# A change to a kernel

A Trainium2 kernel in raw Bass. Each change is traced through the code before it is run; then its result is given, and at the end why.

## The inputs

From the reference program:

~~~python
kernel_name = 'mk_decoder_preln_d1_seqx_r4_b667c4'
~~~

The reference program's inputs, by name, type and shape:

~~~text
x: float32 [4, 512, 256]
ctx_1024: float32 [4, 1601, 256]
L0_attn_Wz_f: float32 [256, 256]
L0_attn_bz_f: float32 [256]
L0_attn_Wh_f: float32 [256, 256]
L0_attn_bh_f: float32 [256]
L0_attn_Wz_b: float32 [256, 256]
L0_attn_bz_b: float32 [256]
L0_attn_Wh_b: float32 [256, 256]
L0_attn_bh_b: float32 [256]
L0_attn_W_out: float32 [512, 256]
L0_attn_b_out: float32 [256]
L0_xattn_Wq: float32 [256, 256]
L0_xattn_Wk: float32 [256, 256]
L0_xattn_Wv: float32 [256, 256]
L0_ffn_Wq: float32 [256, 512]
L0_ffn_bq: float32 [512]
L0_ffn_bn_gamma: float32 [64]
L0_ffn_bn_beta: float32 [64]
L0_ffn_sub_key0: float32 [32, 32]
L0_ffn_sub_key1: float32 [32, 32]
L0_ffn_expert_down: float32 [256, 256]
L0_ffn_expert_up: float32 [256, 256]
~~~

## The kernel

This version passes the check below. Parts that the changes do not touch are left out, as marked.

~~~python
import concourse.bass as bass
from concourse import mybir
from contextlib import ExitStack
F32 = mybir.dt.float32
F32R = mybir.dt.float32r
ALU = mybir.AluOpType
ACT = mybir.ActivationFunctionType
AX = mybir.AxisListType
P = 128
BATCH, SEQ, D = 4, 512, 256
TOKENS = BATCH * SEQ
TPB = SEQ // P
TILES = TOKENS // P
DC = D // P
CTX = 1601
CT = -(-CTX // P)
# ... lines 17 to 20 left out
LN_EPS = BN_EPS = 1e-5
# ... lines 22 to 27 left out
class Stage:
    def __init__(self, nc, ctx, name):
        self.nc, self.ctx, self.name = nc, ctx, name
    def sb(self, name, shape, dt=F32):
        return self.ctx.enter_context(self.nc.sbuf_tensor(f"{self.name}_{name}", shape, dt))
    def ps(self, name, shape, dt=F32):
        return self.ctx.enter_context(self.nc.psum_tensor(f"{self.name}_{name}", shape, dt))
    def sem(self, name):
        return self.ctx.enter_context(self.nc.semaphore(f"{self.name}_{name}"))
def context_pieces(d, keep, b):
    par = b % 2
    th, tl, ch, cl, raw = (keep[n] for n in ("cTh", "cTl", "cNh", "cNl", "raw"))
    out = []
    for k in range(DC):
        for a in range(0, CTX, SEQ):
            e = min(a + SEQ, CTX)
            out.append((d["ctxT"][b, k * P:(k + 1) * P, a:e], lambda s, n=e - a: raw[:, s, 0:n],
                        th[par][:, k, a:e], tl[par][:, k, a:e]))
    for t in range(0, CT - 1, 2):
        out.append((d["ctx"][b, t * P:(t + 2) * P, :].rearrange("(t p) d -> p t d", p=P),
                    lambda s: raw[:, s].rearrange("p (t d) -> p t d", d=D), ch[par][:, t:t + 2], cl[par][:, t:t + 2]))
    out.append((d["ctx"][b, (CT - 1) * P:CTX, :], lambda s: raw[0:CLAST, s, 0:D],
                ch[par][0:CLAST, CT - 1], cl[par][0:CLAST, CT - 1]))
    return out
def split_products(pe, out, pairs):
    n = len(pairs)
    for i, ((lh, ll), (rh, rl)) in enumerate(pairs):
        pe.matmul(out, lh, rh, start=(i == 0), stop=False)
        pe.matmul(out, lh, rl, start=False, stop=False)
        last = pe.matmul(out, ll, rh, start=False, stop=(i == n - 1))
    return last
def rstd_head(dve, link, var, ve):
    link(dve.tensor_scalar(ve, var, LN_EPS, None, ALU.add))
def rstd_tail(dve, link, ve, root, y, t, u, rstd):
    link(dve.reciprocal(y, root))
    link(dve.tensor_tensor(t, y, y, ALU.mult))
    link(dve.scalar_tensor_tensor(out=u, in0=t, scalar=-0.5, in1=ve, op0=ALU.mult, op1=ALU.mult))
    return dve.scalar_tensor_tensor(out=rstd, in0=u, scalar=1.5, in1=y, op0=ALU.add, op1=ALU.mult)
def stage_gru(nc, keep, d):
    x_all, ident, mv2 = keep["x"], keep["ident"], keep["mv2"]
    Mh, Ml, WvTh, WvTl = keep["Mh"], keep["Ml"], keep["WvTh"], keep["WvTl"]
    q0h, q0l = keep["qT0"]
    with ExitStack() as ctx:
        st = Stage(nc, ctx, "gru")
        w = st.sb("w", [P, 4, DC, D])
        wh = st.sb("wh", [P, 4, DC, D], F32R)
        wl = st.sb("wl", [P, 4, DC, D], F32R)
        wout = st.sb("wout", [P, 2 * DC, D])
        wa = st.sb("wa", [P, 2, DC, D])
        wvT = st.sb("wvT", [P, DC, D])
        bias = st.sb("bias", [P, 4, DC])
        nbias = st.sb("nbias", [P, 4, DC])
        bout = st.sb("bout", [P, D])
        stats = st.sb("stats", [P, TILES, 6])
        mv1 = st.sb("mv1", [P, TILES, 2])
        stats2 = st.sb("stats2", [P, TILES, 6])
        ve, root, y0, t0, u0, rstd = (st.sb(n, [P, TILES]) for n in ("ve", "root", "y0", "t0", "u0", "rstd"))
        xn = st.sb("xn", [P, 2, TPB, D])
        xTh = st.sb("xTh", [P, 2, DC, SEQ], F32R)
        xTl = st.sb("xTl", [P, 2, DC, SEQ], F32R)
        z, c, sg, r, g = (st.sb(n, [P, 2, SEQ]) for n in ("z", "c", "sg", "r", "g"))
# ... lines 89 to 108 left out
        pieces = context_pieces(d, keep, 0)
# ... lines 110 to 114 left out
        with nc.Block() as block:
            @block.sync
            def _(sp):
                for b in range(BATCH):
                    sp.dma_start(x_all[:, b * TPB:(b + 1) * TPB, :],
                                 d["x"][b].rearrange("(t p) d -> p t d", p=P)).then_inc(ld_x[b], 16)
                sp.dma_start(wout[:], d["W_out"].rearrange("(k p) n -> p k n", p=P)).then_inc(ld_wout, 16)
                for n, (src, raw, _, _) in enumerate(pieces):
                    if n >= RAW:
                        sp.wait_ge(piece_lo, n - RAW + 1)
                    sp.dma_start(raw(n % RAW), src).then_inc(ld_piece[n % RAW], 16)
            @block.gpsimd
            def _(pool):
                pool.memset(ident[:], 0.0).then_inc(ident_set, 1)
                pool.wait_ge(ident_set, 1)
                pool.affine_select(out=ident[:], in_=ident[:], compare_op=ALU.not_equal, fill=1.0, base=0,
                                   pattern=[[-1, P]], channel_multiplier=1).then_inc(ident_ready, 1)
                for m in range(4):
                    pool.wait_ge(wh_ready, m + 1)
                    pool.tensor_tensor(wl[:, m], w[:, m], wh[:, m].bitcast(F32), ALU.subtract).then_inc(wl_ready, 1)
                for m in (keep["cTh"][0], keep["cTl"][0]):
                    pool.memset(m[:, :, CTX:CPAD].bitcast(F32), 0.0).then_inc(pad_set, 1)
                pool.wait_ge(pad_set, 2)
                pool.wait_ge(ld_small, 32)
                for b in range(BATCH):
                    for u in range(UNITS):
                        n = b * UNITS + u
                        for i in pieces_at(n):
                            pool.wait_ge(piece_hi, i + 1)
                            _, raw, hi, lo = pieces[i]
                            pool.tensor_tensor(lo, raw(i % RAW), hi.bitcast(F32), ALU.subtract).then_inc(piece_lo, 1)
                        pool.wait_ge(gates, 3 * n + 1)
                        pool.wait_ge(g_ready, n + 1)
                        pool.tensor_tensor(z[:, u % 2], z[:, u % 2], g[:, u % 2], ALU.mult).then_inc(zg_ready, 1)
                        if u == 1:
                            pool.wait_ge(xn_ready, b + 1)
                            xb = x_all[:, b * TPB:(b + 1) * TPB, :]
                            pool.tensor_tensor(xb, xb, bout[:].unsqueeze(1).broadcast_to([P, TPB, D]),
                                               ALU.add).then_inc(xb_ready, 1)
            @block.scalar
            def _(act):
# ... lines 156 to 163 left out
                act.activation(root[:, 0:TPB], ve[:, 0:TPB], ACT.Sqrt).then_inc(root_ready, 1)
# ... lines 165 to 168 left out
                act.activation(root[:, TPB:TILES], ve[:, TPB:TILES], ACT.Sqrt).then_inc(root_ready, 1)
# ... lines 170 to 183 left out
                for b in range(BATCH):
                    for u in range(UNITS):
                        n, way, ch = b * UNITS + u, u // DC, u % DC
                        for i in pieces_at(n):
                            act.wait_ge(ld_piece[i % RAW], 16 * (i // RAW + 1))
                            _, raw, hi, _ = pieces[i]
# ... lines 190 to 206 left out
                act.activation(root[:, 0:TPB], ve[:, 0:TPB], ACT.Sqrt).then_inc(root_ready, 1)
# ... lines 208 to 213 left out
            @block.vector
            def _(dve):
                chained = [0]
                def link(ins):
                    chained[0] += 1
                    ins.then_inc(dve_chain, 1)
                    dve.wait_ge(dve_chain, chained[0])
                def moments(tiles, out, stat):
                    for t in tiles:
                        last = dve.bn_stats(stat[:, t], x_all[:, t])
                    link(last)
                    for t in tiles:
                        last = dve.bn_aggr(out[:, t], stat[:, t])
                    link(last)
                def normalise(b):
                    if b >= 2:
                        dve.wait_ge(xT_mm, b - 1)
                    for t in range(TPB):
                        i = b * TPB + t
                        last = dve.tensor_scalar(xn[:, b % 2, t], x_all[:, i], mv1[:, i, 0:1], rstd[:, i:i + 1],
# ... lines 234 to 244 left out
                for n, (a, e) in enumerate(groups):
# ... lines 246 to 248 left out
                    dve.tensor_scalar(ve[:, a:e], mv1[:, a:e, 1], LN_EPS, None, ALU.add).then_inc(ve_ready, 1)
                    dve.wait_ge(ve_ready, n + 1)
                for n, (a, e) in enumerate(groups):
                    dve.wait_ge(root_ready, n + 1)
                    link(rstd_tail(dve, link, ve[:, a:e], root[:, a:e], y0[:, a:e], t0[:, a:e], u0[:, a:e],
# ... lines 254 to 262 left out
                def scan(b, u):
# ... lines 264 to 268 left out
                    keepg, add = c[:, u % 2], z[:, u % 2]
                    if u >= DC:
                        keepg, add = c[:, u % 2, ::-1], z[:, u % 2, ::-1]
                    dve.tensor_tensor_scan(hT[:, b % 2, u], keepg, add, 0.0, ALU.mult, ALU.add).then_inc(h_ready, 1)
                def residual(b):
                    dve.wait_ge(xb_ready, b + 1)
                    xb = x_all[:, b * TPB:(b + 1) * TPB, :]
                    if b < BATCH - 1:
                        for n in range(2):
                            dve.wait_ge(out_mm, TPB * b + 2 * (n + 1))
                            last = dve.tensor_tensor(xb[:, 2 * n:2 * n + 2], pO[:, n], xb[:, 2 * n:2 * n + 2], ALU.add)
                    else:
                        for t in range(TPB):
                            dve.wait_ge(out_mm, TPB * b + t + 1)
                            last = dve.tensor_tensor(xb[:, t], last_bank(t), xb[:, t], ALU.add)
# ... lines 284 to 287 left out
                for b in range(BATCH):
                    for u in range(UNITS):
# ... lines 290 to 292 left out
                        dve.tensor_scalar(r[:, u % 2], hp, bias[:, 2 * way + 1, ch:ch + 1], 0.0,
                                          ALU.add, ALU.max).then_inc(relu_ready, 1)
# ... lines 295 to 297 left out
                        dve.scalar_tensor_tensor(out=g[:, u % 2], in0=sg[:, u % 2], scalar=0.5, in1=r[:, u % 2],
                                                 op0=ALU.min, op1=ALU.add).then_inc(g_ready, 1)
# ... lines 300 to 305 left out
                        if u == 0 and b >= 2:
                            residual(b - 2)
                            if b == 2:
                                dve.tensor_scalar(ve[:, 0:TPB], mv2[:, 0:TPB, 1], LN_EPS, None, ALU.add)\
# ... lines 310 to 314 left out
                link(rstd_tail(dve, link, ve[:, 0:TPB], root[:, 0:TPB], y0[:, 0:TPB], t0[:, 0:TPB], u0[:, 0:TPB],
                               rstd[:, 0:TPB]))
                dve.wait_ge(xT_mm, BATCH - 1)
                for t in range(TPB):
                    last = dve.tensor_scalar(xn[:, 0, t], x_all[:, t], mv2[:, t, 0:1], rstd[:, t:t + 1],
# ... lines 320 to 328 left out
            @block.tensor
            def _(pe):
# ... lines 331 to 402 left out
def stage_attention(nc, keep, d):
    x_all, ident, mv2, mv3 = keep["x"], keep["ident"], keep["mv2"], keep["mv3"]
    Mh, Ml, WvTh, WvTl = keep["Mh"], keep["Ml"], keep["WvTh"], keep["WvTl"]
    cTh, cTl, cNh, cNl = keep["cTh"], keep["cTl"], keep["cNh"], keep["cNl"]
    xT, qT0 = keep["xT0"], keep["qT0"]
    KB = -(-CPAD // SEQ)
    RING = 3
    GROUPS = [range(i, min(i + 4, CT)) for i in range(0, CT, 4)]
    NG = len(GROUPS)
# ... lines 412 to 435 left out
    with ExitStack() as ctx:
        st = Stage(nc, ctx, "att")
        ve, root, y0, t0, u0, rstd = (st.sb(n, [P, TILES]) for n in ("ve", "root", "y0", "t0", "u0", "rstd"))
# ... lines 439 to 460 left out
        pieces = [p for b in range(1, BATCH) for p in context_pieces(d, keep, b)]
        for k in range(DC):
            pieces.append((d["fWq"][k * P:(k + 1) * P, :], lambda s: keep["raw"][:, s], keep["wqh"][:, k], keep["wql"][:, k]))
# ... lines 464 to 469 left out
        def half(it, which, n):
# ... lines 471 to 476 left out
            if kind == "P":
                rows = CLAST if GROUPS[i][-1] == CT - 1 else P
                m = len(GROUPS[i])
                return pT[which][0:rows, GROUPS[i][0]:GROUPS[i][0] + m], \
# ... lines 481 to 492 left out
        with nc.Block() as block:
            @block.sync
            def _(sp):
                for n, (src, raw, _, _) in enumerate(pieces):
                    if n >= RAW:
                        sp.wait_ge(piece_lo, n - RAW + 1)
                    sp.dma_start(raw(n % RAW), src).then_inc(ld_piece[n % RAW], 16)
            @block.gpsimd
            def _(pool):
                for m in (cTh[1], cTl[1]):
                    pool.memset(m[:, :, CTX:CPAD].bitcast(F32), 0.0).then_inc(pad_set, 1)
                for g in range(TILES):
                    for i in pieces_at(g):
                        pool.wait_ge(piece_hi, i + 1)
                        b = i // PIECES + 1
                        if 2 <= b < BATCH:
                            pool.wait_ge(value_mm, NG * TPB * (b - 1))
                        _, raw, hi, lo = pieces[i]
                        pool.tensor_tensor(lo, raw(i % RAW), hi.bitcast(F32), ALU.subtract).then_inc(piece_lo, 1)
            @block.scalar
            def _(act):
                act.wait_ge(ve_ready, 1)
                act.activation(root[:, TPB:], ve[:, TPB:], ACT.Sqrt).then_inc(root_ready, 1)
                def high(it):
                    n = place[it]
                    act.wait_ge(bank_full, n + 1)
                    wait_overwrite(act, it)
                    to, bank = half(it, 0, n)
                    act.activation(to, bank, ACT.Copy).then_inc(bank_high, 1)
                def values(g):
                    act.wait_ge(value_mm, NG * (g + 1))
                    act.wait_ge(rinv_ready, g + 1)
                    if g >= 2:
                        act.wait_ge(bank_full, place[("V", g - 2, 0)] + 1)
                    act.activation(val[:, g % 2], pA[:, 0:D], ACT.Copy, scale=rinv[:, g % 2:g % 2 + 1])\
                        .then_inc(val_ready, 1)
                for g in range(TILES + 2):
                    if 0 <= g - 2 < TILES:
                        values(g - 2)
                    for it in SLOTS[g]:
                        if it[0] == "E":
                            act.wait_ge(max_ready, g + 1)
                            if g >= 2:
                                act.wait_ge(bank_full, place[("P", g - 2, NG - 1)] + 1)
                                act.wait_ge(rinv_ready, g - 1)
                            act.activation(prob[:, g % 2], pS[:, 0:CTX], ACT.Exp, bias=nmax[:, g % 2:g % 2 + 1],
                                           scale=ATT_SCALE, accum_out=rowsum[:, g % 2:g % 2 + 1]).then_inc(exp_ready, 1)
                        elif it[0] not in "AO":
                            high(it)
                    if g < TILES:
                        for i in pieces_at(g):
                            act.wait_ge(ld_piece[i % RAW], 16 * (i // RAW + 1))
                            b = i // PIECES + 1
                            if 2 <= b < BATCH:
                                act.wait_ge(value_mm, NG * TPB * (b - 1))
                            _, raw, hi, _ = pieces[i]
                            act.activation(hi, raw(i % RAW), ACT.Copy).then_inc(piece_hi, 1)
                    if g == TILES - 1:
                        act.wait_ge(ve_ready, 2)
                        act.activation(root[:, 0:TPB], ve[:, 0:TPB], ACT.Sqrt).then_inc(root_ready, 1)
            @block.vector
            def _(dve):
                chained = [0]
                def link(ins):
                    chained[0] += 1
                    ins.then_inc(dve_chain, 1)
                    dve.wait_ge(dve_chain, chained[0])
                def inverse_roots(a, e):
                    return rstd_tail(dve, link, ve[:, a:e], root[:, a:e], y0[:, a:e], t0[:, a:e], u0[:, a:e],
                                     rstd[:, a:e])
                def normalise(b):
                    if b >= 2:
                        dve.wait_ge(bank_full, place[("X", b - 1, DC - 1)] + 1)
                    for t in range(TPB):
                        i = (b % BATCH) * TPB + t
                        mv = mv2 if b < BATCH else mv3
                        last = dve.tensor_scalar(xn[:, t], x_all[:, i], mv[:, i, 0:1], rstd[:, i:i + 1],
# ... lines 570 to 577 left out
                def output(g):
                    n = place[("O", g, 0)]
                    dve.wait_ge(bank_full, n + 1)
                    dve.tensor_tensor(x_all[:, g], pR[:, n % RING, 0:D], x_all[:, g], ALU.add).then_inc(bank_free, 1)
                    dve.wait_ge(bank_free, n + 1)
                    link(dve.bn_stats(stats[:, g], x_all[:, g]))
                    dve.bn_aggr(mv3[:, g], stats[:, g]).then_inc(x3_ready, 1)
                def row_max(g):
# ... lines 586 to 589 left out
                    link(last)
                    link(dve.tensor_reduce(tmax[:, h:h + 1], mx[:, h], AX.X, ALU.max))
                    dve.tensor_scalar(nmax[:, h:h + 1], tmax[:, h:h + 1], -ATT_SCALE, None, ALU.mult).then_inc(max_ready, 1)
                for t in range(TILES - TPB, TILES):
                    last = dve.bn_stats(stats[:, t], x_all[:, t])
                link(last)
                for t in range(TILES - TPB, TILES):
                    last = dve.bn_aggr(mv2[:, t], stats[:, t])
                link(last)
                dve.tensor_scalar(ve[:, TPB:], mv2[:, TPB:, 1], LN_EPS, None, ALU.add).then_inc(ve_ready, 1)
                for g in range(TILES + 2):
# ... lines 601 to 613 left out
                    if g == 0:
                        dve.wait_ge(root_ready, 1)
                        link(inverse_roots(TPB, TILES))
                    if g % TPB == 0 and g // TPB + 1 < BATCH:
                        normalise(g // TPB + 1)
                    if g == TPB + 1:
                        dve.wait_ge(x3_ready, TPB)
                        dve.tensor_scalar(ve[:, 0:TPB], mv3[:, 0:TPB, 1], LN_EPS, None, ALU.add).then_inc(ve_ready, 1)
                    if g == TILES - 1:
                        dve.wait_ge(root_ready, 2)
                        link(inverse_roots(0, TPB))
                        normalise(BATCH)
            @block.tensor
            def _(pe):
# ... lines 628 to 641 left out
                def item(it):
                    kind, a, i = it
                    if kind == "A":
# ... lines 645 to 647 left out
                        for kt in GROUPS[i]:
# ... lines 649 to 669 left out
                    elif kind == "P":
                        pe.wait_ge(exp_ready, a + 1)
                        for m, kt in enumerate(GROUPS[i]):
                            rows = CLAST if kt == CT - 1 else P
                            last = pe.transpose(bank[0:rows, m * P:(m + 1) * P], prob[:, a % 2, kt * P:kt * P + rows],
                                                ident[:])
                    elif kind == "V":
                        pe.wait_ge(val_ready, a + 1)
                        for k in range(DC):
                            last = pe.transpose(bank[:, k * P:(k + 1) * P], val[:, a % 2, k * P:(k + 1) * P], ident[:])
                    else:
                        pe.wait_ge(bank_free, place[("V", a, 0)] + 1)
                        last = split_products(pe, bank[:, 0:D], [
                            ((vT[0][:, a % 2, k], vT[1][:, a % 2, k]), (WvTh[:, k], WvTl[:, k])) for k in range(DC)])
                    last.then_inc(bank_full, 1)
                for g in range(TILES + 2):
                    if g < TILES:
                        scores(g)
                    for it in SLOTS[g]:
                        if it[0] != "E":
                            item(it)
def stage_ffn(nc, keep, d):
    x_all, ident, mv3 = keep["x"], keep["ident"], keep["mv3"]
    wqh, wql = keep["wqh"], keep["wql"]
    PER = 2
    GROUPS = TILES // PER
    HALVES = 2 * HEADS
    ROW = KEYS + TOPK
    ABOVE = 8.0
    FIRSTS = EXPERTS // KEYS
    COLS = PER * P
    WEIGH, SUM = 5, 3
    PB = 3
    QS = BATCH * QC
    ES = BATCH * DC
    with ExitStack() as ctx:
        st = Stage(nc, ctx, "ffn")
        down = st.sb("down", [P, DC, D])
        dnh, dnl = (st.sb(n, [P, DC, D], F32R) for n in ("dnh", "dnl"))
        up = st.sb("up", [P, DC, D])
        bq = st.sb("bq", [P, QC])
        affine = st.sb("affine", [P, 2])
        key = st.sb("key", [P, P])
        keysq, keyn, keyT = st.sb("keysq", [P, P]), st.sb("keyn", [P, P]), st.sb("keyT", [P, P])
        k2, kroot, ky, kt, ku, kinv = (st.sb(n, [P, 1]) for n in ("k2", "kroot", "ky", "kt", "ku", "kinv"))
        pair = st.sb("pair", [P, P])
        group_of = st.sb("group_of", [P, 4])
        ve, root, y0, t0, u0, rstd = (st.sb(n, [P, TILES]) for n in ("ve", "root", "y0", "t0", "u0", "rstd"))
        xn = st.sb("xn", [P, 2, TPB, D])
        xTs = [keep["xT0"]] + [[st.sb(f"xT{b}{n}", [P, DC, SEQ], F32R) for n in "hl"] for b in range(1, BATCH)]
        qT = st.sb("qT", [P, QC, TOKENS])
        gT = st.sb("gT", [P, DC, TOKENS])
        stats = st.sb("stats", [P, QS, 6])
        mv, avg = st.sb("mv", [P, 2]), st.sb("avg", [P, 2])
        nmean, diff, bve, broot, by, bt, bu, brstd = (
            st.sb(n, [P, 1]) for n in ("nmean", "diff", "bve", "broot", "by", "bt", "bu", "brstd"))
        bn = st.sb("bn", [P, 2])
        sq = st.sb("sq", [P, QC, COLS])
        n2, nroot, ny, nt, nu, ninv = (st.sb(n, [P, 2, PER * HALVES]) for n in ("n2", "nroot", "ny", "nt", "nu", "ninv"))
        s = st.sb("s", [P, 2, PER, HALVES, ROW])
# ... lines 730 to 742 left out
        hT = st.sb("hT", [P, 2, DC, P])
        y = st.sb("y", [P, 2, D])
        pT = pW = st.ps("pT", [P, DC, SEQ])
        pO = st.ps("pO", [P, 2, SEQ])
        pS = st.ps("pS", [P, 2, SEQ])
        pK = pN = st.ps("pK", [P, SEQ])
        pB = st.ps("pB", [P, SEQ])
        def query_bank(n):
            return pO[:, n % 4] if n % 4 < 2 else pS[:, n % 4 - 2]
        def expert_bank(m):
            return pO[:, m % 4] if m % 4 < 2 else pT[:, m % 4 - 2]
        ld_down, ld_small, ld_key, ld_up = st.sem("ld_down"), st.sem("ld_small"), st.sem("ld_key"), st.sem("ld_up")
        zeroed, pair_ready, const_ready, dve_chain = (st.sem(n) for n in ("zeroed", "pair_ready", "const_ready", "dve_chain"))
        ve_ready, root_ready, down_high, down_low = (st.sem(n) for n in ("ve_ready", "root_ready", "down_high", "down_low"))
        keyn_ready, key_mm, key_ready = st.sem("keyn_ready"), st.sem("key_mm"), st.sem("key_ready")
        xn_ready, xT_mm, xTh_ready, xTl_ready = (st.sem(n) for n in ("xn_ready", "xT_mm", "xTh_ready", "xTl_ready"))
        query_mm, query_read, expert_mm, gelu_ready = (
            st.sem(n) for n in ("query_mm", "query_read", "expert_mm", "gelu_ready"))
        mv_ready, avg_mm, bn_ready = st.sem("mv_ready"), st.sem("avg_mm"), st.sem("bn_ready")
        sq_ready, norm_mm, n2_ready, nroot_ready = (
            st.sem(n) for n in ("sq_ready", "norm_mm", "n2_ready", "nroot_ready"))
        q_ready_dve, q_ready_pool, q_ready_act = (st.sem(n) for n in ("q_ready_dve", "q_ready_pool", "q_ready_act"))
        score_mm, s_ready, top_ready, e_ready, etop_ready = (
            st.sem(n) for n in ("score_mm", "s_ready", "top_ready", "e_ready", "etop_ready"))
        weights_ready, prod_ready, prod_done, weight_mm, h_ready, out_mm = (
            st.sem(n) for n in ("weights_ready", "prod_ready", "prod_done", "weight_mm", "h_ready", "out_mm"))
        out_read, y_ready, stored = st.sem("out_read"), st.sem("y_ready"), st.sem("stored")
        ADD = WEIGH + 2
        POOL_ADDS = TILES - WEIGH
        NT = 1
        FIRST_POOL, FIRST_ACT = 2, 4
        LAG = TILES - WEIGH + 1
        LASTS = TILES - PER
        SHARE = 5
        def wait_query(eng, n, chunks):
            if n < FIRST_POOL:
                eng.wait_ge(q_ready_dve, QC * n + chunks)
            elif n < FIRST_ACT:
                eng.wait_ge(q_ready_pool, QC * (n - FIRST_POOL) + chunks)
            else:
                eng.wait_ge(q_ready_act, QC * (n - FIRST_ACT) + chunks)
        def outer(eng, i, a, b):
            n, t = i // PER, i % PER
            shape = [P, b - a, FIRSTS, KEYS]
            return eng.tensor_tensor(prod[:, i % PB, a:b].rearrange("p h (i j) -> p h i j", j=KEYS),
                                     first[:, n % 2, t, a:b].unsqueeze(3).broadcast_to(shape),
                                     second[:, n % 2, t, a:b].unsqueeze(2).broadcast_to(shape), ALU.mult)
        with nc.Block() as block:
            @block.sync
            def _(sp):
                sp.dma_start(bq[:], d["fbq"]).then_inc(ld_small, 16)
                sp.dma_start(affine[:], d["bn"]).then_inc(ld_small, 16)
                sp.dma_start(down[:], d["downT"].rearrange("(k p) n -> p k n", p=P)).then_inc(ld_down, 16)
                sp.wait_ge(zeroed, 1)
                for h in range(2):
                    for half in range(2):
                        q = (2 * h + half) * HALF
                        sp.dma_start(key[q:q + HALF, q:q + HALF], d["keys"][half]).then_inc(ld_key, 16)
                sp.dma_start(up[:], d["up"].rearrange("(c p) n -> p c n", p=P)).then_inc(ld_up, 16)
                o = d["out"].rearrange("b (t p) d -> (b t) p d", p=P)
                for i in range(TILES):
                    sp.wait_ge(y_ready, i + 1)
                    sp.dma_start(o[i], x_all[:, i]).then_inc(stored, 16)
                sp.wait_ge(stored, 16 * TILES)
            @block.gpsimd
            def _(pool):
                pool.memset(key[:], 0.0).then_inc(zeroed, 1)
                pool.memset(pair[:], 0.0).then_inc(pair_ready, 1)
                pool.memset(group_of[:], 0.0).then_inc(const_ready, 1)
                for n, off in enumerate((0, QD, -QD)):
                    pool.wait_ge(pair_ready, n + 1)
                    pool.affine_select(out=pair[:], in_=pair[:], compare_op=ALU.not_equal, fill=0.5, base=off,
                                       pattern=[[-1, P]], channel_multiplier=1).then_inc(pair_ready, 1)
                pool.wait_ge(const_ready, 1)
                pool.wait_ge(pair_ready, 4)
                for q in range(4):
                    pool.memset(group_of[q * HALF:(q + 1) * HALF, q:q + 1], 1.0).then_inc(const_ready, 1)
                pool.wait_ge(const_ready, 5)
                pool.memset(s[:, :, :, :, KEYS:ROW], ABOVE).then_inc(const_ready, 1)
                pool.wait_ge(bn_ready, 1)
                for n in range(FIRST_POOL, FIRST_ACT):
                    for c in range(QC):
                        q = qT[:, c, n * COLS:(n + 1) * COLS]
                        pool.tensor_scalar(q, q, bn[:, 0:1], bn[:, 1:2], ALU.mult, ALU.add).then_inc(q_ready_pool, 1)
                def add_output(i):
                    pool.wait_ge(out_read, i + 1)
                    pool.tensor_tensor(x_all[:, i], y[:, i % 2], x_all[:, i], ALU.add).then_inc(y_ready, 1)
                for i in range(TILES):
                    n, t = i // PER, i % PER
                    if t == 0:
                        for j in range(max(i - ADD, 0), i - ADD + PER):
                            add_output(j)
                    pool.wait_ge(weights_ready, n + 1)
                    if i >= PB:
                        pool.wait_ge(weight_mm, i - PB + 1)
                    if i < LASTS:
                        outer(pool, i, 0, HEADS // 2).then_inc(prod_ready, 1)
                        pool.wait_ge(prod_ready, i + 1)
                        last = prod[:, i % PB, 0, EXPERTS - 1:EXPERTS]
                        pool.tensor_tensor(last, last, clamped[:, n % 2, t:t + 1], ALU.add).then_inc(prod_done, 1)
                        outer(pool, i, HEADS // 2, HEADS).then_inc(prod_done, 1)
                    else:
                        outer(pool, i, SHARE, HEADS).then_inc(prod_done, 1)
                for i in range(TILES - ADD, POOL_ADDS):
                    add_output(i)
            @block.scalar
            def _(act):
                act.wait_ge(ve_ready, 1)
                act.activation(root[:, TPB:], ve[:, TPB:], ACT.Sqrt).then_inc(root_ready, 1)
# ... lines 852 to 902 left out
                for n in range(GROUPS):
                    if n >= 1 and n + 1 < GROUPS:
# ... lines 905 to 908 left out
                    for t in range(PER):
                        i = PER * n + t
                        exponentials(i)
                        if i - WEIGH - 1 >= 0:
                            read_output(i - WEIGH - 1)
                    act.wait_ge(top_ready, PER * (n + 1))
                    act.activation(etop[:, n % 2], top[:, n % 2, :, :, TOPK:], ACT.Exp).then_inc(etop_ready, 1)
                    if n >= 1 and n + 1 < GROUPS:
# ... lines 917 to 923 left out
                for i in range(TILES - WEIGH - 1, POOL_ADDS):
                    read_output(i)
            @block.vector
            def _(dve):
# ... lines 928 to 934 left out
                def link(ins):
                    need(note(ins))
                def normalise(b):
                    if b >= 3:
                        dve.wait_ge(xT_mm, b - 2)
                    for t in range(TPB):
                        i = b * TPB + t
                        last = dve.tensor_scalar(xn[:, b % 2, t], x_all[:, i], mv3[:, i, 0:1], rstd[:, i:i + 1],
# ... lines 943 to 949 left out
                dve.tensor_scalar(ve[:, TPB:], mv3[:, TPB:, 1], LN_EPS, None, ALU.add).then_inc(ve_ready, 1)
                dve.wait_ge(root_ready, 1)
                link(rstd_tail(dve, link, ve[:, TPB:], root[:, TPB:], y0[:, TPB:], t0[:, TPB:], u0[:, TPB:], rstd[:, TPB:]))
                normalise(1)
                dve.wait_ge(ld_key, 64)
                link(dve.tensor_tensor(keysq[:], key[:], key[:], ALU.mult))
                link(dve.tensor_reduce(ku[:], keysq[:], AX.X, ALU.add))
                dve.tensor_scalar(k2[:], ku[:], NORM_EPS ** 2, None, ALU.max).then_inc(ve_ready, 1)
                for b in range(BATCH):
# ... lines 959 to 966 left out
                    if b == 0:
                        dve.wait_ge(ve_ready, 2)
                        dve.wait_ge(root_ready, 2)
                        link(rstd_tail(dve, link, k2[:], kroot[:], ky[:], kt[:], ku[:], kinv[:]))
# ... lines 971 to 976 left out
                link(last)
                dve.bn_aggr(mv[:], stats[:]).then_inc(mv_ready, 1)
                dve.wait_ge(avg_mm, 1)
                dve.tensor_scalar(avg[:, 1:2], pB[:, 1:2], BN_EPS, None, ALU.add)
                dve.tensor_scalar(nmean[:], pB[:, 0:1], -1.0, None, ALU.mult)
                link(dve.tensor_tensor(diff[:], mv[:, 0:1], pB[:, 0:1], ALU.subtract))
                dve.tensor_scalar(bve[:], diff[:], diff[:], avg[:, 1:2], ALU.mult, ALU.add).then_inc(ve_ready, 1)
                dve.wait_ge(ve_ready, 3)
                dve.wait_ge(root_ready, 3)
                link(rstd_tail(dve, link, bve[:], broot[:], by[:], bt[:], bu[:], brstd[:]))
                link(dve.tensor_tensor(bn[:, 0:1], affine[:, 0:1], brstd[:], ALU.mult))
                dve.tensor_scalar(bn[:, 1:2], bn[:, 0:1], nmean[:], affine[:, 1:2], ALU.mult, ALU.add).then_inc(bn_ready, 1)
                dve.wait_ge(bn_ready, 1)
                def normed(n):
                    for c in range(QC):
                        q = qT[:, c, n * COLS:(n + 1) * COLS]
                        dve.tensor_scalar(q, q, bn[:, 0:1], bn[:, 1:2], ALU.mult, ALU.add).then_inc(q_ready_dve, 1)
# ... lines 994 to 997 left out
                def inverse_norm_steps(n):
# ... lines 999 to 1011 left out
                    norms_at.append(note(dve.scalar_tensor_tensor(out=ninv[:, h], in0=u, scalar=1.5, in1=yy,
                                                                  op0=ALU.add, op1=ALU.mult)))
# ... lines 1014 to 1035 left out
                def weights(n, norm_step):
# ... lines 1037 to 1040 left out
                    sums = note(dve.tensor_reduce(total[:].rearrange("p t h s -> p (t h s)"),
                                                  etop[:, h].rearrange("p t g k -> p (t g) k"), AX.X, ALU.add))
# ... lines 1043 to 1054 left out
                    owned = note(dve.tensor_reduce(sum1[:].rearrange("p t h -> p (t h)"), raw1[:], AX.X, ALU.add))
# ... lines 1056 to 1066 left out
                    dve.tensor_reduce(clamped[:, h], restn[:], AX.X, ALU.add)
# ... lines 1068 to 1072 left out
                def shared_products(i):
                    n, t = i // PER, i % PER
                    dve.wait_ge(weights_ready, n + 1)
                    dve.wait_ge(weight_mm, i - PB + 1)
                    a = note(outer(dve, i, 0, 1))
                    outer(dve, i, 1, SHARE)
                    last = prod[:, i % PB, 0, EXPERTS - 1:EXPERTS]
                    need(a)
                    dve.tensor_tensor(last, last, clamped[:, n % 2, t:t + 1], ALU.add).then_inc(prod_done, 1)
                def weigh(i):
                    dve.wait_ge(weight_mm, i + 1)
                    if i >= 2:
                        dve.wait_ge(out_mm, i - 1)
                    dve.tensor_tensor(hT[:, i % 2], pW[:, i % 2, 0:DC * P].rearrange("p (c n) -> p c n", n=P),
                                      gT[:, :, i * P:(i + 1) * P], ALU.mult).then_inc(h_ready, 1)
                def output(i):
                    dve.wait_ge(out_mm, i + 1)
                    dve.wait_ge(y_ready, i)
                    dve.tensor_tensor(x_all[:, i], pO[:, i % 2, 0:D], x_all[:, i], ALU.add).then_inc(y_ready, 1)
                norms_at, picked_at = [], []
                normed(0)
                normed(1)
                squares(0)
                for _ in inverse_norm_steps(0):
                    pass
                dve.wait_ge(const_ready, 6)
                for i in range(TILES):
                    n, t = i // PER, i % PER
                    top_scores(i, lambda: weigh(i - WEIGH) if i >= WEIGH else squares(1) if i == 0 else None)
                    if i == TILES - 1:
                        weigh(i - WEIGH + 1)
                    if t == PER - 1:
                        if 1 <= n and n + 1 < GROUPS:
                            squares(n + 1)
                        weights(n, inverse_norm_steps(n + 1) if n + 1 < GROUPS else iter(range(PER * 2)))
                for i in range(TILES - WEIGH + 1, TILES):
                    if i - LAG < PER:
                        shared_products(LASTS + i - LAG)
                    weigh(i)
                    if i - 1 >= POOL_ADDS:
                        output(i - 1)
                output(TILES - 1)
            @block.tensor
            def _(pe):
                def transposes(b):
                    pe.wait_ge(xn_ready, b)
                    if b >= 2:
                        pe.wait_ge(xTl_ready, b - 1)
                    for k in range(DC):
                        for t in range(TPB):
                            last = pe.transpose(pT[:, k, t * P:(t + 1) * P], xn[:, b % 2, t, k * P:(k + 1) * P],
                                                ident[:])
                    last.then_inc(xT_mm, 1)
                def expert_product(m):
                    b, c = m // DC, m % DC
                    if m < 2:
                        pe.wait_ge(query_read, QS - 3 + m)
                    elif m < 4:
                        pe.wait_ge(xTl_ready, BATCH - 1)
                    else:
                        pe.wait_ge(gelu_ready, m - 3)
                    split_products(pe, expert_bank(m), [
                        ((dnh[:, k, c * P:(c + 1) * P], dnl[:, k, c * P:(c + 1) * P]), (xTs[b][0][:, k], xTs[b][1][:, k]))
                        for k in range(DC)]).then_inc(expert_mm, 1)
                def norms(n):
                    pe.wait_ge(sq_ready, n + 1)
# ... lines 1139 to 1183 left out
                            transposes(b + 1)
                    if b == 1:
                        pe.wait_ge(keyn_ready, 1)
                        pe.transpose(pK[:, 0:P], keyn[:], ident[:]).then_inc(key_mm, 1)
                pe.wait_ge(down_low, 1)
                expert_product(0)
                pe.wait_ge(pair_ready, 4)
                pe.wait_ge(mv_ready, 1)
                pe.matmul(pB[:, 0:2], pair[:], mv[:], start=True, stop=True).then_inc(avg_mm, 1)
                for m in range(1, 3):
                    expert_product(m)
                pe.wait_ge(const_ready, 6)
                pe.wait_ge(key_ready, 1)
                pe.wait_ge(query_read, QS)
                scores(0)
                norms(0)
                scores(1)
                expert_product(3)
                norms(1)
                scores(2)
                norms(2)
                scores(3)
                for m in range(4, ES):
                    expert_product(m)
                pe.wait_ge(gelu_ready, ES)
                pe.wait_ge(ld_up, 16)
                for i in range(TILES):
                    n, t = i // PER, i % PER
                    if t == NT and 2 <= n and n + 1 < GROUPS:
                        norms(n + 1)
                    if 3 <= i and i + 1 < TILES:
                        scores(i + 1)
                    if 0 <= i - WEIGH - 1:
                        mix(i - WEIGH - 1)
                    if 0 <= i - SUM:
                        sum_heads(i - SUM)
                mix(TILES - WEIGH - 1)
                for i in range(TILES - SUM, TILES):
                    mix(i - 2)
                    sum_heads(i)
                mix(TILES - 2)
                mix(TILES - 1)
def program(nc, d, upto="all"):
    with ExitStack() as ctx:
        st = Stage(nc, ctx, "keep")
        keep = {"x": st.sb("x", [P, TILES, D]), "ident": st.sb("ident", [P, P]), "mv2": st.sb("mv2", [P, TILES, 2]),
                "mv3": st.sb("mv3", [P, TILES, 2])}
        for n in ("Mh", "Ml", "WvTh", "WvTl"):
            keep[n] = st.sb(n, [P, DC, D], F32R)
        for n in ("wqh", "wql"):
            keep[n] = st.sb(n, [P, DC, QC * P], F32R)
        keep["xT0"] = [st.sb(n, [P, DC, SEQ], F32R) for n in ("xT0h", "xT0l")]
        with ExitStack() as inner:
            att = Stage(nc, inner, "context")
            keep["raw"] = att.sb("raw", [P, RAW, SEQ])
            keep["qT0"] = [att.sb(n, [P, DC, SEQ], F32R) for n in ("qT0h", "qT0l")]
            def halves(i):
                for n in ("cTh", "cTl"):
                    keep.setdefault(n, []).append(att.sb(f"{n}{i}", [P, DC, CPAD], F32R))
                for n in ("cNh", "cNl"):
                    keep.setdefault(n, []).append(att.sb(f"{n}{i}", [P, CT, D], F32R))
            halves(0)
            stage_gru(nc, keep, d)
            if upto == "x1":
                dump(nc, keep["x"], d["out"])
                return
            halves(1)
            stage_attention(nc, keep, d)
            if upto == "x2":
                dump(nc, keep["x"], d["out"])
                return
        stage_ffn(nc, keep, d)
def dump(nc, x_all, out):
    with ExitStack() as c:
        s = c.enter_context(nc.semaphore("dumped"))
        with nc.Block() as block:
            @block.sync
            def _(sp):
                sp.dma_start(out.rearrange("b (t p) d -> p (b t) d", p=P), x_all[:]).then_inc(s, 16)
                sp.wait_ge(s, 16)
def layout(np, i):
    def by_feature(v):
        return v.reshape(-1, P).T
    a = {"x": i["x"], "ctx": i["ctx_1024"], "ctxT": i["ctx_1024"].transpose(0, 2, 1),
         "W_out": i["L0_attn_W_out"], "b_out": i["L0_attn_b_out"],
         "xWq": i["L0_xattn_Wq"], "xWk": i["L0_xattn_Wk"], "xWvT": i["L0_xattn_Wv"].T,
         "gate_bias": np.stack([by_feature(i["L0_attn_" + n]) for n in ("bz_f", "bh_f", "bz_b", "bh_b")], 1),
         "fWq": i["L0_ffn_Wq"], "downT": i["L0_ffn_expert_down"].T, "up": i["L0_ffn_expert_up"],
         "fbq": by_feature(i["L0_ffn_bq"]),
         "bn": np.stack([np.concatenate([i["L0_ffn_bn_gamma"]] * 2), np.concatenate([i["L0_ffn_bn_beta"]] * 2)], 1),
         "keys": np.stack([i["L0_ffn_sub_key0"], i["L0_ffn_sub_key1"]])}
    for n in ("Wz_f", "Wh_f", "Wz_b", "Wh_b"):
        a[n] = i["L0_attn_" + n]
    return {n: np.ascontiguousarray(v) for n, v in a.items()}
def kernel(**inputs):
    import numpy as np
    import concourse.bacc as bacc
    from concourse.bass_utils import run_bass_kernel_spmd
    nc = bacc.Bacc("TRN2", target_bir_lowering=False, num_devices=1)
    arrays = layout(np, {n: np.asarray(v) for n, v in inputs.items()})
    d = {n: nc.dram_tensor(f"in_{n}", v.shape, mybir.dt.from_np(v.dtype), kind="ExternalInput").ap()
         for n, v in arrays.items()}
    d["out"] = nc.dram_tensor("out", (BATCH, SEQ, D), F32, kind="ExternalOutput").ap()
    program(nc, d)
    r = run_bass_kernel_spmd(nc, [{f"in_{n}": v for n, v in arrays.items()}], core_ids=[0])
    return r.results[0]["out"]
~~~

## The check

Each version is built for the chip and then run in the instruction-level simulator with its race detector on. The run must end, and the outputs must be finite and agree with the reference within bounds. A version can fail by a data race, a semaphore race, a deadlock, NaN or inf, wrong values, a read of memory that it has not written, or a refusal by the build. The simulator fills memory that was never written with NaN and refuses most reads of bytes that still belong to an earlier tile. The race detector takes semaphore waits and drains, with what follows from them, as order. Queue order serves between TensorE's matmuls and transposes, except in the row-tile case below; on another engine it does not order a compute instruction's write after an earlier compute instruction's read, whatever the distance. It also counts as data races, when nothing orders them, two engines on one PSUM bank and 32-partition quadrant, reads included; two matmuls from different row tiles of one tiling mode into one bank and quadrant; and two Pool instructions in which different Q7 cores both read or both write the same 16 partitions, the cores being counted from each operand's start partition. A wait on an engine's compute instruction covers its earlier compute instructions. Most reads of SBUF or PSUM bytes last written under another tensor's name are refused, padding included.

## Change 1, to the kernel above

~~~diff
--- before.py
+++ after.py
@@ -698,7 +698,7 @@
     ABOVE = 8.0
     FIRSTS = EXPERTS // KEYS
     COLS = PER * P
-    WEIGH, SUM = 5, 3
+    WEIGH, SUM = 6, 3
     PB = 3
     QS = BATCH * QC
     ES = BATCH * DC
~~~

### Trace

1. The diff has one hunk: `WEIGH` goes from 5 to 6. With TILES = 16, PER = 2 and GROUPS = 8, the derived names become `ADD` 8 (was 7), `POOL_ADDS` 10 (was 11) and `LAG` 11 (was 12). `LASTS` stays 14 and `SUM` stays 3. It touches the schedules of `weigh`, `output`, `mix`, `read_output` and `add_output`, banks `pW` and `pO`, buffers `hT` and `y`, and semaphores `h_ready`, `out_mm`, `out_read` and `y_ready`. No shape changes, so no space sum is needed.

2. Vector, `weigh`. In the main loop `weigh(i - WEIGH) if i >= WEIGH` gives weigh(0) at i=6, weigh(4) at i=10 and weigh(9) at i=15. The i=15 line `weigh(i - WEIGH + 1)` gives weigh(10). The tail `range(TILES - WEIGH + 1, TILES)` is 11..15. Does every tile occur once? 0..9, 10, 11..15: yes. At i=0 the callback is `squares(1)`, as before.

3. Vector, `shared_products` and `output`. The guard `i - LAG < PER` holds for i=11 and i=12, giving tiles 14 and 15, both shares that Pool leaves out. `if i - 1 >= POOL_ADDS` gives output(10) at i=11 through output(14) at i=15, then `output(TILES - 1)`. Tiles 10..15 are covered.

4. Pool, `add_output`. At i=0, 2, 4 and 6 the range ends at or below 0, so it is empty. i=8 gives 0,1; i=10 gives 2,3; i=14 gives 6,7. The tail `range(TILES - ADD, POOL_ADDS)` is 8,9. Tiles 0..9 are complete, matching output(10), which waits `y_ready` at 10.

5. Scalar, `read_output`. `i - WEIGH - 1 >= 0` gives 0 at i=7, 7 at i=14 and 8 at i=15; the tail `range(9, 10)` gives 9. That is 0..9, matching Pool. Pool at i=14 needs read_output(7), which ACT issues at its i=14, so the printed order closes no cycle there.

6. TensorE, `mix`. `if 0 <= i - WEIGH - 1` gives mix(0) at i=7, mix(4) at i=11 and mix(8) at i=15. Then `mix(TILES - WEIGH - 1)` is mix(9). Then `for i in range(TILES - SUM, TILES)` runs 13, 14, 15 with `mix(i - 2)`: mix(11), mix(12), mix(13). The last two lines give mix(14) and mix(15). Where is mix(10)? With 5 the loop reached mix(9) and the single line gave mix(10), joining the literal `i - 2` at 11. With 6 nothing calls mix(10). Fifteen mixes are issued for sixteen tiles.

7. Does the delayed weigh stall `sum_heads` first? The body of `sum_heads` is left out. PE i=15 issues mix(8) before sum_heads(12). If bank `pW[:, 0]` needs weigh(10) drained, that weigh waits `weight_mm` 11 and `out_mm` 9, and mix(8) supplies the ninth mix. In middle trips, at PE i, `scores(i + 1)` precedes sum_heads(i-3), so top_scores(i+1) with weigh(i-5) inside it can proceed. The printed order shows no earlier cycle.

8. Follow the missing mix. The body of `mix` is left out; its counterpart waits `out_mm` at i+1 in `output` and i-1 in `weigh` match one increment per tile. After mix(9) `out_mm` is 10. weigh(11) waits 10 and passes. mix(11) raises it to 11. output(10) waits 11, passes, and reads `pO[:, 0]`, which still holds tile 8's product: a wrong tile 10. weigh(12) waits 11 and passes; mix(12) makes 12, mix(13) 13, mix(14) 14, mix(15) 15. output(11) through output(14) wait 12 through 15, each met one mix late.

9. The final `output(TILES - 1)` runs `dve.wait_ge(out_mm, i + 1)` with i=15, so it needs 16. TensorE has finished with 15, and no other engine is shown raising `out_mm`. Vector never makes its last `y_ready` increment, so Sync stops at `sp.wait_ge(y_ready, i + 1)` for 16.

10. Could a race come earlier? weigh(12) reuses `hT[:, 0]` only after `out_mm` 11, and weigh(13) reuses `hT[:, 1]` after 12, which is mix(12), later in TensorE order than mix(11), its last reader. Whether mix(12) waits for output(10) before writing `pO[:, 0]` lies in the omitted body. That leaves a possible fault, not a shown one.

11. Weighing: the stale tile 10 would be wrong values, but outputs are compared only after the run ends. The wait for a sixteenth `out_mm` increment cannot be met on any schedule. The forecast is a hang at the last output, with a race in hidden lines a minor alternative.

Verdict before the run: it deadlocks (chance of passing: 2 in 100).

### Result

The version deadlocked.

~~~text
DeadlockException: Deadlock detected!
simulate(): machine quiescent with 5 timeline(s) still parked — deadlock:
  Core 0: DVE is stuck at I-5750 (EventSemaphore, just before kernel.py:1091): ffn_out_mm (Sem210) is 15 and must be >= 16. Everything found on this core that adds to it has run; PE I-6477 (Matmult, kernel.py:1171) is the last in program order.
  Core 0: ACT is stuck at I-6484 (EventSemaphore, just after kernel.py:898): barrier_Pool_Activation_PE_DVE_SP_release (Sem97) is 0 and must be >= 1. PL I-6493 (EventSemaphore) would add 4, but comes 1 instruction after I-6492, where PL is stuck.
  Core 0: SP is stuck at I-4294 (DMACopy, kernel.py:805): ffn_y_ready (Sem212) is 15 and must be >= 16. DVE I-5751 (TensorTensor, kernel.py:1091) would add 1, but comes 1 instruction after I-5750, where DVE is stuck.
  Core 0: PE is stuck at I-6486 (EventSemaphore, just after kernel.py:1171): barrier_Pool_Activation_PE_DVE_SP_release (Sem97) is 0 and must be >= 1. PL I-6493 (EventSemaphore) would add 4, but comes 1 instruction after I-6492, where PL is stuck.
  Core 0: PL is stuck at I-6492 (EventSemaphore, just after kernel.py:829): barrier_Pool_Activation_PE_DVE_SP_gather (Sem96) is 2 and must be >= 4. DVE I-6487 (Drain, just after kernel.py:1091) would add 1, but comes 3 instructions after I-5750, where DVE is stuck; 1 more instruction would add to it.
~~~

## Trying a fix

Steps 6 and 9 found this. DVE I-5750 is the last `output`, with `ffn_out_mm` at 15 of 16; SP's `ffn_y_ready` at 15 of 16 follows, and the other three stand at the closing barrier. TensorE must issue mix(10) between mix(9) and mix(11), whatever `WEIGH` is.

~~~diff
--- before.py
+++ after.py
@@ -1218,5 +1218,6 @@
                     if 0 <= i - SUM:
                         sum_heads(i - SUM)
-                mix(TILES - WEIGH - 1)
+                for i in range(TILES - WEIGH - 1, TILES - SUM - 2):
+                    mix(i)
                 for i in range(TILES - SUM, TILES):
                     mix(i - 2)
~~~

The range is 9 and 10, so sixteen mixes run in tile order and `out_mm` reaches 16. The added mix needs weigh(10), which waits for `weight_mm` 11 and `out_mm` 9, both already supplied, so no cycle appears. output(10) now reads its own product. The risk is a left-out wait in `mix` that suits only the old split at tile 11, although it likely follows `POOL_ADDS`. Chance of passing: 88 in 100.

The patched version passed the check.

The pass confirms that with mix(10) issued the counts close and tile 10 comes out right, with no race or new wait cycle; the patched version was not run on a chip. The patch cures the fault and keeps `WEIGH` at 6. The forecast's remark on waits inside `mix` guessed at left-out lines. Counting the mixes alone, the new range issues each one once for `WEIGH` from 4 to 15; at 3 the main loop would already issue mix(11), which the drain repeats.

## Why change 1 failed

A wait above the total of all increments never ends; the rule comes from the code and the message. Before the change the value 5 protected these lines: the loop ended at mix(9), the single line gave mix(10), and the literal `i - 2` continued at 11.

A chip would hang too. The Trainium skill's page on debugging hangs names an unsatisfiable semaphore wait as a cause (not run).

The trace in hindsight. Step 6 decided the case by listing every mix, and step 9 carried the count to the last wait; both hold. The result settles step 7: no earlier stall came, since PE reached the end barrier. Pool reached it as well, in line with the tile coverage in step 4. Steps 7, 8 and 10 rested partly on the left-out bodies of `sum_heads` and `mix`; no race was reported before the stop. The wrong tile 10 of step 8 stays unobserved, since the failing run did not reach the comparison. The patched version issues mix(10), so it does not have that second fault.

To carry over. When a pipeline depth constant changes, list the stage calls of each engine over main loop, single lines and tail, and check that every tile occurs once, above all where the tail uses a literal such as `i - 2`. Then compare the total of increments with the largest wait.
